# A change to a kernel

A Trainium2 kernel in raw Bass. Each change is traced through the code before it is run; then its result is given, and at the end why.

## The inputs

From the reference program:

~~~python
kernel_name = 'mk_perceiver_d2_seqx_r4_2e2080'
~~~

The reference program's inputs, by name, type and shape:

~~~text
x: float32 [1, 256, 512]
ctx_2048: float32 [1, 4096, 512]
L0_xattn_Wq: float32 [512, 512]
L0_xattn_Wk: float32 [512, 512]
L0_xattn_Wv: float32 [512, 512]
L0_attn_Wq: float32 [512, 512]
L0_attn_bq: float32 [512]
L0_attn_Bq: float32 [16, 512]
L0_attn_Aq: float32 [512, 16]
L0_attn_Wk: float32 [512, 512]
L0_attn_bk: float32 [512]
L0_attn_Bk: float32 [16, 512]
L0_attn_Ak: float32 [512, 16]
L0_attn_Wv: float32 [512, 512]
L0_attn_bv: float32 [512]
L0_attn_Bv: float32 [16, 512]
L0_attn_Av: float32 [512, 16]
L0_attn_Wo: float32 [512, 512]
L0_attn_bo: float32 [512]
L0_attn_Bo: float32 [16, 512]
L0_attn_Ao: float32 [512, 16]
L0_ffn_gate_w: float32 [16, 512]
L0_ffn_w_gate: float32 [16, 512, 352]
L0_ffn_w_up: float32 [16, 512, 352]
L0_ffn_w_down: float32 [16, 352, 512]
L0_ffn_ws_gate: float32 [512, 704]
L0_ffn_ws_up: float32 [512, 704]
L0_ffn_ws_down: float32 [704, 512]
L1_xattn_wq: float32 [512, 512]
L1_xattn_bq: float32 [512]
L1_xattn_wkv: float32 [1024, 512]
L1_xattn_bkv: float32 [1024]
L1_xattn_wp: float32 [512, 512]
L1_xattn_bp: float32 [512]
L1_attn_wq: float32 [512, 512]
L1_attn_wk: float32 [512, 128]
L1_attn_wv: float32 [512, 128]
L1_attn_wo: float32 [512, 512]
L1_ffn_wg: float32 [32, 512]
L1_ffn_w1: float32 [32, 512, 192]
L1_ffn_v1: float32 [32, 512, 192]
L1_ffn_w2: float32 [32, 192, 512]
~~~

## The kernel

This version passes the check below. Parts that the changes do not touch are left out, as marked.

~~~python
from contextlib import ExitStack
import concourse.bass as bass
import numpy as np
from concourse import mybir
F32 = mybir.dt.float32
F32R = mybir.dt.float32r
F16 = mybir.dt.float16
BF16 = mybir.dt.bfloat16
I32 = mybir.dt.int32
ALU = mybir.AluOpType
ACT = mybir.ActivationFunctionType
AX = mybir.AxisListType.X
P = 128
D = 512
NC = D // P
# ... lines 16 to 18 left out
MT = M // P
# ... lines 20 to 136 left out
XH = 32
# ... lines 138 to 166 left out
def stage_cross0(nc, g, A):
    with ExitStack() as ctx:
# ... lines 169 to 172 left out
        HH, HP, HG = XH // 2, XH // 4, XH // 8
        HW = HH * XHD
        STEPS = 2 * MT
        SLOTS = 4
# ... lines 177 to 181 left out
        ctx_raw = sb("ctx_raw", [P, SLOTS, NC * P], F32)
        ctx_loaded = [sem(f"ctx_loaded{n}") for n in range(SLOTS)]
# ... lines 184 to 203 left out
        ctx_hi = sb("ctx_hi", [P, SLOTS, NC * P], F32R)
        ctx_lo = sb("ctx_lo", [P, SLOTS, NC * P], F32R)
# ... lines 206 to 210 left out
        k_raw = sb("k_raw", [P, SLOTS, HW], F32)
# ... lines 212 to 215 left out
        probs = [sb("probs", [P, HG, 4 * L], F32), w_raw]
# ... lines 217 to 222 left out
        (ctx_hi_ready, ctx_split, consts_ready, k_projected, v_projected, k_squared, k_copied, k_step, k_scaled,
         k_stacked, vals_ready, scores_ready, probs_ready, pv_done, acc_taken) = (
             sem(n) for n in (
                 "ctx_hi_ready", "ctx_split", "consts_ready", "k_projected", "v_projected", "k_squared", "k_copied",
                 "k_step", "k_scaled", "k_stacked", "vals_ready", "scores_ready",
                 "probs_ready", "pv_done", "acc_taken"))
# ... lines 229 to 238 left out
        k_part, v_part = kv_bank[:, 0:HW], spare_bank[:, HW:2 * HW]
        def turns(eng, body, rounds=MT // SLOTS - 1):
            for half in range(2):
                at = half * MT
                body(at, 0, at)
                with eng.Fori(0, rounds) as i:
                    for u in range(SLOTS):
                        body(4 * i + at + 1 + u, (1 + u) % SLOTS, at + 1)
                for n in range(at + 1 + SLOTS * rounds, at + MT):
                    body(n, n % SLOTS, n)
        def half_of(n):
            return n // MT
        with nc.Block() as block:
            @block.sync
            def _(sp):
# ... lines 254 to 260 left out
                def load_next(n, s, at):
                    row = (n + SLOTS) % MT if isinstance(n, int) else n + SLOTS - (MT if at >= MT else 0)
                    sp.wait_ge(ctx_split, n + 1)
                    load_context(sp, s, row)
                for n in range(1, SLOTS):
# ... lines 266 to 271 left out
                for n in range(2, SLOTS):
# ... lines 273 to 277 left out
                def body(n, s, at):
                    if at + 2 * SLOTS < STEPS:
                        load_next(n + SLOTS, s, at)
                    if EARLY_LOADS <= at < EARLY_LOADS + NC:
                        load_early(at - EARLY_LOADS)
                    if at + 2 < STEPS:
                        turn(n + 2, (s + 2) % SLOTS, at + 2)
                turns(sp, body, MT // SLOTS - 3)
            @block.gpsimd
            def _(pool):
                pool.memset(vals[:, :, :, XHD:XHD + 1], 1.0).then_inc(consts_ready, 1)
            @block.tensor
            def _(pe):
                def project(s, c, out, at):
                    a = [b[:, s, c * P:(c + 1) * P] for b in (ctx_hi, ctx_lo)]
                    w = [b[:, c, at:at + HW] for b in (w_hi, w_lo)]
                    return product3(pe, out, a, w, c == 0, c == NC - 1)
                def keys(n, s, half, out):
                    pe.wait_ge(ctx_split, n + 1)
                    for c in range(NC):
                        if isinstance(n, int) and n == 0:
                            pe.wait_ge(w_split, c + 1)
                        last = project(s, c, out, half * D)
                    last.then_inc(k_projected, 1)
                def values(s, half, out, cs=range(NC)):
                    for c in cs:
                        last = project(s, c, out, half * D + HW)
                        if c == NC - 1:
                            last.then_inc(v_projected, 1)
                def score(n, s, half, grp):
                    pe.wait_ge(probs_ready, 4 * n + grp + 1)
                    for b in range(2):
                        for a in range(2):
                            rows = slice(64 * a, 64 * a + 64)
                            last = pe.matmul(s_bank[2 * (grp % 2) + a][:, b * L:(b + 1) * L],
                                             keysT[rows, s % 2, 2 * grp + b, :],
                                             q_rows[rows, half * HP + 2 * grp + b, :], start=True, stop=True)
                    last.then_inc(scores_ready, 1)
                def weigh(n, s, grp):
                    pe.wait_ge(probs_ready, 4 * n + grp + 1 + 2)
                    for q in range(4):
                        at = (q % 2) * 2 * L + (q // 2) * L
                        last = pe.matmul(acc[grp // 2][32 * q:32 * q + XHD + 1, (grp % 2) * L:(grp % 2 + 1) * L],
                                         vals[:, s % 2, 4 * grp + q, :], probs[s % 2][:, grp, at:at + L],
                                         start=False, stop=False, skip_group_check=True)
                    last.then_inc(pv_done, 1)
                def clear():
                    for b in acc:
                        pe.matmul(b, g.zeros[:, 0:P], g.zeros[:, :], start=True, stop=False, skip_group_check=True)
                pe.wait_ge(wq_loaded, 16)
                for t in range(NT):
                    for c in range(NC):
                        last = pe.matmul(s_bank[t], g.xnT[:, c, t * P:(t + 1) * P], wq[:, c, :],
                                         start=(c == 0), stop=(c == NC - 1))
                    last.then_inc(q_projected, 1)
                keys(0, 0, 0, k_part)
                keys(1, 1, 0, spare_bank[:, 0:HW])
                values(0, 0, spare_bank[:, HW:2 * HW])
                pe.wait_ge(k_copied, 1)
                keys(2, 2, 0, k_part)
                pe.wait_ge(q_stacked, 1)
                for p in range(XP):
                    o16 = (acc + s_bank[2:4])[p // 4].bitcast(F16)
                    for t in range(NT):
                        last = pe.transpose(o16[:, (p % 4) * L + t * P:(p % 4) * L + (t + 1) * P],
                                            q_stack[:, t, 2 * p:2 * p + 2, :, :].rearrange("p h s d -> p (h s d)"),
                                            g.ident16[:, :])
                    if p % 4 == 3:
                        last.then_inc(q_turned, 1)
                pe.wait_ge(q_placed, 4)
                clear()
                pe.wait_ge(consts_ready, 1)
                def body(n, s, at):
                    half = half_of(at)
                    pe.wait_ge(keys_turned[s % 2], 8 * (n - s % 2) + 16)
                    for grp in (0, 1):
                        score(n, s, half, grp)
                    if at + 3 < STEPS:
                        pe.wait_ge(k_copied, n + 3)
                        if at + 3 == MT:
                            pe.wait_ge(w_split, 2 * NC)
# ... lines 359 to 365 stand in the diff
                        for grp in (2, 3):
                            weigh(n - 1, (s + 3) % SLOTS, grp)
                    if at == MT:
                        pe.wait_ge(acc_taken, 2)
# ... lines 370 to 377 stand in the diff
            @block.scalar
            def _(act):
                def round_w(half, c):
                    act.wait_ge(w_loaded[half][c], 16)
                    cols = slice(half * D, (half + 1) * D)
                    act.activation(w_hi[:, c, cols], w_raw[:, c, cols], ACT.Copy).then_inc(w_rounded, 1)
                def take_keys(n, s, src):
                    act.wait_ge(k_projected, n + 1)
                    act.activation(sq[:, s % 2, :], src, ACT.Square).then_inc(k_squared, 1)
                    act.activation(k_raw[:, s, :], src, ACT.Copy).then_inc(k_copied, 1)
                def take_values(n, s, src):
                    act.wait_ge(v_projected, n + 1)
                    act.activation(vals[:, s % 2, :, 0:XHD], heads_of(src, XHD), ACT.Copy).then_inc(vals_ready, 1)
                act.sem_inc(probs_ready, 2)
                for c in range(NC):
                    round_w(0, c)
                for t in range(NT):
                    act.wait_ge(q_projected, t + 1)
                    act.activation(q_sq[:, t, :], s_bank[t], ACT.Square).then_inc(q_squared, 1)
                take_keys(0, 0, k_part)
                act.wait_ge(v_projected, 1)
                take_keys(1, 1, spare_bank[:, 0:HW])
                take_values(0, 0, spare_bank[:, HW:2 * HW])
                for c in range(NC):
                    round_w(1, c)
                for b in (0, 2):
                    act.wait_ge(q_turned, b + 1)
                    act.activation(q_rows[:, 4 * b:4 * b + 4, :].rearrange("p a n -> p (a n)"),
                                   (acc + s_bank[2:4])[b].bitcast(F16), ACT.Copy).then_inc(q_placed, 1)
                act.wait_ge(k_step, 1)
                take_keys(2, 2, k_part)
                def body(n, s, at):
                    def exps(grp):
                        act.wait_ge(scores_ready, 4 * n + grp + 1)
                        if at:
                            act.wait_ge(pv_done, 4 * n + grp - 3)
                        act.activation(probs[s % 2][:, grp, :],
                                       g.psum[:, 2 + 2 * (grp % 2):4 + 2 * (grp % 2), :].rearrange("p b n -> p (b n)"),
                                       ACT.Exp).then_inc(probs_ready, 1)
                    if at == 1:
                        act.wait_ge(w_split, 2 * NC)
                    exps(0)
                    exps(1)
                    if at == MT:
                        act.wait_ge(pv_done, 4 * MT + HG)
                        act.activation(oT[:, 0:2, :].rearrange("p a n -> p (a n)"), acc[0],
                                       ACT.Copy).then_inc(acc_taken, 1)
                    if at + 3 < STEPS:
                        if s % 2:
                            act.wait_ge(k_step, 6 * n + 7)
                        take_keys(n + 3, (s + 3) % SLOTS, k_part)
                    exps(2)
                    exps(3)
                    if at + 1 < STEPS:
                        take_values(n + 1, s + 1, v_part)
                turns(act, body)
            @block.vector
            def _(dve):
                def split_ctx(n, s):
                    dve.wait_ge(ctx_loaded[s], 16 * (n // 4 + 1) if isinstance(n, int) else n * 4 + 16 - 4 * s)
                    dve.tensor_copy(ctx_hi[:, s, :], ctx_raw[:, s, :]).then_inc(ctx_hi_ready, 1)
                    dve.wait_ge(ctx_hi_ready, n + 1)
                    dve.tensor_tensor(ctx_lo[:, s, :], ctx_raw[:, s, :], ctx_hi[:, s, :].bitcast(F32),
                                      ALU.subtract).then_inc(ctx_split, 1)
                def split_w(half, c):
                    dve.wait_ge(w_rounded, NC * half + c + 1)
                    cols = slice(half * D, (half + 1) * D)
                    dve.tensor_tensor(w_lo[:, c, cols], w_raw[:, c, cols], w_hi[:, c, cols].bitcast(F32),
                                      ALU.subtract).then_inc(w_split, 1)
                def norm_two(n):
                    count = n * (K_STEPS // 2)
                    dve.wait_ge(k_squared, n + 2)
                    dve.tensor_reduce(ss[:, :], sq[:, :, :].rearrange("p a (h d) -> p (a h) d", d=XHD), AX,
                                      ALU.add).then_inc(k_step, 1)
                    dve.wait_ge(k_step, count + 1)
                    dve.tensor_scalar(ms[:, :], ss[:, :], 1.0 / XHD, RMS_EPS, ALU.mult, ALU.add).then_inc(k_step, 1)
                    dve.wait_ge(k_step, count + 2)
                    rsqrt(dve, rs[:, :], ms[:, :], rs_tmp[:, :], k_step, count + 2)
                def stack(n, s):
                    scale = rs[:, (s % 2) * HH:(s % 2 + 1) * HH].unsqueeze(2).to_broadcast([P, HH, XHD])
                    raw3, k3 = heads_of(k_raw[:, s, :], XHD), heads_of(kn[:, :], XHD)
                    dve.wait_ge(k_copied, n + 1)
                    now = k_stack[:, s % 2, :, :, :]
                    if not (isinstance(n, int) and n < 2):
                        dve.wait_ge(keys_turned[s % 2], 8 * (n - s % 2))
                    dve.tensor_tensor(now[:, :, 0, :], raw3, scale, ALU.mult).then_inc(k_scaled, 1)
                    dve.tensor_tensor(k3, raw3, scale, ALU.mult).then_inc(k_scaled, 1)
                    dve.wait_ge(k_scaled, 3 * n + 2)
                    dve.tensor_tensor(now[:, :, 2, :], k3, now[:, :, 0, :],
                                      ALU.subtract).then_inc(k_scaled, 1)
                    dve.wait_ge(k_scaled, 3 * n + 3)
                    dve.tensor_copy(now[:, :, 1::2, :], now[:, :, 0::2, :]).then_inc(k_stacked, 1)
                dve.sem_inc(pv_done, HG)
                split_ctx(0, 0)
                for c in range(NC):
                    split_w(0, c)
                split_ctx(1, 1)
                split_ctx(2, 2)
                for t in range(NT):
                    dve.wait_ge(q_squared, t + 1)
                    dve.tensor_reduce(q_ss[:, t * XH:(t + 1) * XH], heads_of(q_sq[:, t, :], XHD), AX,
                                      ALU.add).then_inc(q_step, 1)
                dve.wait_ge(q_step, NT)
                dve.tensor_scalar(q_ss[:, :], q_ss[:, :], XHD * RMS_EPS, None, ALU.add).then_inc(q_step, 1)
                dve.wait_ge(q_step, NT + 1)
                rsqrt(dve, q_rs[:, :], q_ss[:, :], q_tmp[:, :], q_step, NT + 1)
                count = NT + 1 + RSQRT_STEPS
                for t in range(NT):
                    scale = q_rs[:, t * XH:(t + 1) * XH].unsqueeze(2).to_broadcast([P, XH, XHD])
                    raw3 = heads_of(s_bank[t], XHD)
                    dve.tensor_tensor(q_stack[:, t, :, 0, :], raw3, scale, ALU.mult).then_inc(q_step, 1)
                    dve.tensor_tensor(heads_of(qn[:, t, :], XHD), raw3, scale, ALU.mult).then_inc(q_step, 1)
                for t in range(NT):
                    dve.wait_ge(q_step, count + 2 * NT)
                    dve.tensor_tensor(q_stack[:, t, :, 1, :], heads_of(qn[:, t, :], XHD), q_stack[:, t, :, 0, :],
                                      ALU.subtract).then_inc(q_step, 1)
                dve.wait_ge(q_step, count + 3 * NT)
                dve.tensor_copy(q_stack[:, :, :, 2:4, :].rearrange("p t h s d -> p (t h) (s d)"),
                                q_stack[:, :, :, 0:2, :].rearrange("p t h s d -> p (t h) (s d)")
                                ).then_inc(q_stacked, 1)
                norm_two(0)
                stack(0, 0)
                stack(1, 1)
                for b in (1, 3):
                    dve.wait_ge(q_turned, b + 1)
                    dve.tensor_copy(q_rows[:, 4 * b:4 * b + 4, :].rearrange("p a n -> p (a n)"),
                                    (acc + s_bank[2:4])[b].bitcast(F16)).then_inc(q_placed, 1)
                split_ctx(3, 3)
                def early(k):
                    i, step = k // 5, k % 5
                    if step == 0:
                        for m in range(NC):
                            dve.wait_ge(early_loaded[NC * i + m], 16)
                    w = (g.x1_wq, g.x1_wp)[i]
                    grid_step(dve, step, [w[:, m, :] for m in range(NC)], e_grid[:, i, :], e_per_grid[:, i, :],
                              early_grid, i * GRID_STEPS[-1] * NC)
                def body(n, s, at):
                    if at + 4 < STEPS:
                        dve.wait_ge(v_projected, n + 1)
                        split_ctx(n + 4, s)
                    if at == MT:
                        dve.wait_ge(pv_done, 4 * MT + HG)
                        dve.tensor_copy(oT[:, 2:4, :].rearrange("p a n -> p (a n)"), acc[1]).then_inc(acc_taken, 1)
                    if s % 2 == 0 and at + 3 < STEPS:
                        norm_two(n + 2)
                    if at + 2 < STEPS:
                        stack(n + 2, (s + 2) % SLOTS)
# ... lines 525 to 529 left out
                turns(dve, body, MT // SLOTS - 2)
# ... lines 531 to 563 left out
def attention_core(nc, g, tag, pairs, scale, q_of, k_of, pv_of, mask, outT):
    LAG, TAKE_LAG, S_BANKS, SLOTS = 4, 2, 4, 5
    items = pairs * NT
    with ExitStack() as ctx:
# ... lines 568 to 571 left out
        masked = sb("masked", [P, SLOTS, 2, L], F32) if mask is not None else None
        probs = sb("probs", [P, SLOTS, 2, L], F32)
# ... lines 574 to 578 left out
        (scores_ready, masked_ready, peak_ready, shift_ready, exps_ready, inverse_ready, probs_a_ready, probs_b_ready, turned,
         probsT_ready, pv_done) = (sem(n) for n in ("scores_ready", "masked_ready", "peak_ready", "shift_ready",
                                                    "exps_ready", "inverse_ready", "probs_a_ready", "probs_b_ready", "turned",
                                                    "probsT_ready", "pv_done"))
        with nc.Block() as block:
            @block.tensor
            def _(pe):
                def turn(i):
# ... lines 587 to 590 left out
                    for kt in range(NT):
                        for a in range(2):
                            n = kt * 2 + a
                            last = pe.transpose(g.bank[4 + i % 2][:, n * P:(n + 1) * P],
                                                probs[:, i % SLOTS, a, kt * P:(kt + 1) * P], g.ident[:, :])
                    last.then_inc(turned, 1)
                def values(p):
                    pe.wait_ge(probsT_ready, NT * p + NT)
                    for v, a, kt, o, start in pv_of(p):
                        last = pe.matmul(o, v, probsT[:, p % 2, kt, a, :], start=start, stop=True,
                                         skip_group_check=True)
                    last.then_inc(pv_done, 1)
                for i in range(items + LAG + 1):
# ... lines 604 to 611 left out
                    if n >= 0 and n % 2:
                        values(n // 2)
            @block.vector
            def _(dve):
                def scores_of(i):
                    return g.bank[i % S_BANKS][:, :].rearrange("p (a k) -> p a k", a=2)
                def hide(i):
                    dve.wait_ge(scores_ready, i + 1)
                    if i >= SLOTS:
                        dve.wait_ge(exps_ready, 2 * (i - SLOTS) + 2)
                    dve.tensor_tensor(masked[:, i % SLOTS, :, :], scores_of(i),
                                      mask[:, i % 2, :].unsqueeze(1).to_broadcast([P, 2, L]),
                                      ALU.add).then_inc(masked_ready, 1)
                def find_peak(i):
# ... lines 626 to 628 left out
                    else:
                        dve.wait_ge(masked_ready, i + 1)
                        s = masked[:, i % SLOTS, :, :]
# ... lines 632 to 638 left out
                def divide(i):
                    dve.wait_ge(inverse_ready, i + 1)
                    dve.tensor_scalar(probs[:, i % SLOTS, 1, :], probs[:, i % SLOTS, 1, :],
# ... lines 642 to 654 left out
                dve.wait_ge(pv_done, pairs)
                dve.tensor_copy(outT[:, 0:2, :].rearrange("p c n -> p (c n)"), g.bank[6][:, :])
            @block.gpsimd
            def _(pool):
                for i in range(items):
                    pool.wait_ge(inverse_ready, i + 1)
                    pool.tensor_scalar(probs[:, i % SLOTS, 0, :], probs[:, i % SLOTS, 0, :],
                                       inverse[:, i, 0:1], None, ALU.mult).then_inc(probs_a_ready, 1)
            @block.scalar
            def _(act):
                def exps(i):
                    act.wait_ge(shift_ready, i + 1)
                    if i >= SLOTS:
                        act.wait_ge(turned, i - SLOTS + 1)
                    for a in range(2):
                        s = (masked[:, i % SLOTS, a, :] if mask is not None
                             else g.bank[i % S_BANKS][:, a * L:(a + 1) * L])
                        act.activation(probs[:, i % SLOTS, a, :], s, ACT.Exp, bias=shift[:, i, a:a + 1],
                                       scale=scale, accum_out=total[:, i, a:a + 1]).then_inc(exps_ready, 1)
                def take(i):
                    p, t = i // 2, i % 2
                    act.wait_ge(turned, i + 1)
                    if p >= 2:
                        act.wait_ge(pv_done, p - 1)
# ... lines 679 to 686 left out
                act.wait_ge(pv_done, pairs)
# ... lines 688 to 832 left out
def stage_attn1(nc, g, A):
    with ExitStack() as ctx:
# ... lines 835 to 857 left out
        (wq_loaded, wk_loaded, wv_loaded, wo_loaded, k_cleared, mask_cleared, mask_cut, mask_made, v_cleared,
         k_done, k_taken, k_stored, k_placed, q_done, q_taken, q_placed, v_done, v_taken, tops_ready, tops_read, peak_turned,
         peak_taken, peak_placed, scores_ready, probs_ready, pv_done, inverted, divided, out_done) = (
             sem(n) for n in (
# ... lines 862 to 864 left out
                 "scores_ready", "probs_ready", "pv_done", "inverted", "divided", "out_done"))
# ... lines 866 to 872 left out
        with nc.Block() as block:
# ... lines 874 to 912 left out
            def _(pe):
# ... lines 914 to 942 left out
                def weigh(n):
# ... lines 944 to 953 left out
                    last.then_inc(pv_done, 1)
# ... lines 955 to 1006 left out
            def _(dve):
# ... lines 1008 to 1020 left out
                for p in range(PAIRS):
                    dve.wait_ge(pv_done, 2 * p + 2)
# ... lines 1023 to 1030 left out
            def _(act):
# ... lines 1032 to 1042 left out
                for n in range(B_KV):
                    act.wait_ge(scores_ready, n + 1)
                    if n >= 2:
                        act.wait_ge(pv_done, n - 1)
# ... lines 1047 to 1050 left out
def grid_step(dve, step, tiles, grid, per_grid, done, count):
    def col(a, i):
        return a[:, i:i + 1]
    T = range(len(tiles))
# ... lines 1055 to 1079 left out
def stage_cross1(nc, g, A):
    with ExitStack() as ctx:
# ... lines 1082 to 1094 left out
        with ExitStack() as c2:
# ... lines 1096 to 1133 left out
            CHUNKS, UNITS, STEPS, BANKS = MT // 4, 4, 4, 4
# ... lines 1135 to 1383 left out
        with ExitStack() as c4:
            RING, LAG, BANKS = Y_PAIRS, 4, 4
            probs = sb("probs", [P, Y_PAIRS, 2 * L], F32, c4)
            warm = sb("warm", [P, 1], F32, c4)
            s_ready, probs_ready, pv_done, added = (
                sem(n) for n in ("s_ready", "probs_ready", "pv_done", "added"))
# ... lines 1390 to 1397 left out
            with nc.Block() as block:
# ... lines 1399 to 1426 left out
                def _(act):
                    def body(T, v, first, prep):
                        for p in range(0, Y_PAIRS, 2):
                            n = 8 * T + p
                            act.wait_ge(s_ready, n + 2)
                            act.wait_ge(pv_done, n + 2)
# ... lines 1433 to 1440 left out
                def _(pe):
# ... lines 1442 to 1449 left out
                    def values(T, v, p):
                        for a in range(2):
                            h = 2 * p + a
                            grp, q = h // 4, h % 4
                            last = pe.matmul(g.bank[4 + grp // 2][32 * q:32 * q + 32, (grp % 2) * L:(grp % 2 + 1) * L],
                                             vals[:, T, h * Y_HD:(h + 1) * Y_HD], probs[:, p, a * L:(a + 1) * L],
                                             start=False, stop=False, skip_group_check=True)
                        if p in pe_sums(v):
                            last = add_up(p, probs)
                        last.then_inc(pv_done, 1)
                    def body(T, v, first, prep):
# ... lines 1461 to 1463 left out
                        for p in range(0, Y_PAIRS, LAG):
# ... lines 1465 to 1475 left out
                            if p >= LAG or not first:
                                pe.wait_ge(probs_ready, n + BANKS)
                                for b in range(LAG):
                                    if p >= LAG:
                                        values(T, v, p + b - LAG)
                                    else:
                                        values(T - 1, v - 1, p + b - LAG + Y_PAIRS)
                    pe.sem_inc(pv_done, RING)
# ... lines 1484 to 1486 left out
                    for p in range(Y_PAIRS - LAG, Y_PAIRS):
                        values(MT - 1, 3, p)
# ... lines 1489 to 2210 left out
~~~

## The check

Each version is built for the chip and then run in the instruction-level simulator with its race detector on. The run must end, and the outputs must be finite and agree with the reference within bounds. A version can fail by a data race, a semaphore race, a deadlock, NaN or inf, wrong values, a read of memory that it has not written, or a refusal by the build. The simulator fills memory that was never written with NaN and refuses most reads of bytes that still belong to an earlier tile.

## Change 1, to the kernel above

~~~diff
--- before.py
+++ after.py
@@ -359,7 +359,7 @@
                         keys(n + 3, (s + 3) % SLOTS, half_of(at + 3), k_part)
                     pe.wait_ge(vals_ready, n + 1)
                     if at + 1 < STEPS:
-                        values((s + 1) % SLOTS, half_of(at + 1), v_part, range(NC // 2))
+                        values((s + 1) % SLOTS, half_of(at + 1), v_part, range(NC))
                     for grp in (2, 3):
                         score(n, s, half, grp)
                     if at:
@@ -370,8 +370,6 @@
                         clear()
                     for grp in (0, 1):
                         weigh(n, s, grp)
-                    if at + 1 < STEPS:
-                        values((s + 1) % SLOTS, half_of(at + 1), v_part, range(NC // 2, NC))
                 turns(pe, body)
                 for grp in (2, 3):
                     weigh(STEPS - 1, (STEPS - 1) % SLOTS, grp)
~~~

### Trace

1. The diff, in order.
 - Hunk 1: the `values` call for step n+1 that stands before `score(n, s, half, 2)` goes from chunks `range(NC // 2)` (0, 1) to `range(NC)` (0 to 3). It touches `v_part` (`spare_bank[:, HW:2 * HW]`), reads of `ctx_hi`/`ctx_lo` slot (s+1)%4, and the increment of `v_projected`.
 - Hunk 2: the later call for chunks 2 and 3, after `weigh(n, s, 0/1)`, is removed. No wait goes with it.

2. Constants: XH=32, so HH=16, HG=4, NC=4, SLOTS=4. `values` increments `v_projected` only at `c == NC - 1`. Each step still increments once, and values(m) still brings it to m+1. Counts are unchanged; only the place moves.

3. Are the operands of chunks 2 and 3 ready at the earlier place? values(1) in body 0 reads ctx slot 1. `keys(1, 1, ...)` already waited `ctx_split` 2 and read all four chunks. For the second half, `if at + 3 == MT: pe.wait_ge(w_split, 2 * NC)` precedes it. The operands are present.

4. Is `v_part` free? `pe.wait_ge(vals_ready, n + 1)` stands before the call: ACT has copied values(n) out. The old chunk 0 relied on the same wait for the same bytes, and the next write into this region again waits for vals_ready n+2. This part is ordered, and the accumulation group is now contiguous.

5. DVE uses `dve.wait_ge(v_projected, n + 1)` before `split_ctx(n + 4, s)`, which rewrites slot s. Value n+1 means values(n) is finished; keys(n) came before it on PE, and the Trainium skill's TensorE page states that matmuls complete in program order. The ctx slot is free.

6. A cycle? The earlier matmuls wait on nothing new. At `at == MT`, PE does values, score 2 and 3, weigh(MT-1, 2/3), then `wait_ge(acc_taken, 2)`. ACT and DVE wait pv_done 4*MT+4, which weigh(MT-1, 3) brings: HG + 4*(MT-1) + 4 = 4*MT+4. No cycle arises.

7. Who else hears `v_projected`? ACT: `act.wait_ge(v_projected, n + 1)`, then it writes `vals[:, s % 2, :, 0:XHD]`. `vals` has two slots. In body n ACT calls `take_values(n + 1, s + 1, v_part)`, overwriting slot (n+1)%2, which holds the values of step n-1.

8. Who reads that slot last? `weigh(n - 1, (s + 3) % SLOTS, grp)` for grp 2 and 3, in PE body n, after score(n, 2/3). It reads heads `4 * grp + q`, that is 8 to 15, and ACT writes all 16 heads.

9. Before the change, chunk 3 of values(n+1) came after those weighs on PE, so `v_projected` n+2 implied they had finished. Now it fires before score(n, 2). Does another ACT wait cover the read?
 - Trip n=1: exps(2) waits scores_ready 7 and pv_done 4+2-3=3; exps(3) waits scores_ready 8 and pv_done 4. The initial `dve.sem_inc(pv_done, HG)` already gives 4. Score(1, 3), which brings scores_ready to 8, is issued before weigh(0, 2).
 - take_keys(4) waits k_projected 5 and k_step 13; both come from work before these weighs: keys(4) precedes the values call, and the norm chain depends on squared keys.
 - take_values(2) waits v_projected 3, now given before score(1, 2).
 - The read weigh(0, 3) brings pv_done to 8. Nothing on ACT waits for more than 4 here.

10. Middle trip n=10: weigh(9, 3) brings pv_done to 4+36+4=44, while exps(3) waits 40+3-3=40, which is weigh(8, 3). The one wait that would cover it is `at == MT` (4*MT+4), and that serves a single trip. On the last trip `if at + 1 < STEPS` skips take_values. The gap exists in nearly every trip.

11. The opposite direction: weigh(n-1, 3) waits probs_ready 4(n-1)+3+1+2=4n+2, brought by exps(n-1, 3). It does not wait on take_values(n+1) either. So ACT's write and PE's read of the same `vals` bytes are unordered. Time usually favours the read, since ACT must first finish exps(3), but duration is not a semaphore. The Trainium skill's overview warns that engines run independently and that unsynchronised access to the same memory is a hazard.

12. Weighing: `v_part`, the ctx slots, the counts and deadlock all close. The missing edge from weigh(n-1, 2/3) to take_values(n+1) exists on every schedule, first at n=1. Wrong values would need the write actually to overtake the read, so the forecast is that the race detector reports first, on `vals`.

Verdict before the run: it fails with a data race (chance of passing: 4 in 100).

### Result

The version failed with a data race.

~~~text
RaceCondition: Single-core race (core 0)
WRITE(x0_vals) without proper synchronization with prior op READ(x0_vals) which is PE instruction #187, but this WRITE is only synchronized with PE instructions through #186.
Prior Instruction I-717 :  PE Matmult wait:S[x0_probs_ready]>=R[PE_tmp_714] out=[dt.float32@psum_set+512:[[4096, 17], [1, 256]]] in=[dt.float32@x0_probs_set+2048:[[4096, 128], [1, 256]], dt.float32@x0_vals_set+136:[[544, 128], [1, 17]]] start_tensor_calc=False stop_tensor_calc=False tile_size=(128, 32) tile_position=(0, 0) 
Current Instruction I-1911 : ACT Activation wait:S[x0_v_projected]>=R[Activation_tmp_1908] out=[dt.float32@x0_vals_set:[[544, 128], [17, 16], [1, 16]]] in=[dt.float32@psum_set+3840:[[4096, 128], [1, 256]], 0, 1, 0] func=ActivationFunctionType.Copy  update:S[x0_vals_ready]++1
~~~

## Trying a fix

Step 9 found this: the READ at `x0_vals_set+136` is head 8 of slot 0, `weigh(0, 2)`, PE #187; the WRITE is `take_values(2)`. ACT's waits reach only #186. The copy needs `weigh(n - 1, 3)`, whose increment brings `pv_done` to 4 + 4n.

~~~diff
--- before.py
+++ after.py
@@ -428,4 +428,5 @@
                     exps(3)
                     if at + 1 < STEPS:
+                        act.wait_ge(pv_done, 4 * n + HG)
                         take_values(n + 1, s + 1, v_part)
                 turns(act, body)
~~~

The wait orders ACT's copy after every read of the old `vals` slot. In body 0 it asks only for the initial HG. Later, `weigh(n - 1, 3)` needs `score(n, 3)`, which needs `exps(n, 1)`, and `exps(n - 1, 3)`; both precede the new wait on ACT, so no cycle arises. At MT, `acc_taken` also comes earlier. The remaining risk is a left-out line, such as the body of SP's `turn`, that relied on the later `v_projected`. Chance of passing: 91 in 100.

The patched version passed the check.

The pass confirms that the added wait supplies the missing edge and creates no deadlock; the patched version was not run on a chip. It cures the fault and keeps both hunks of the change. The copy of values n+1 can no longer overlap `weigh(n - 1, ..., 2/3)`, an overlap the passing kernel did not have either. The pass also reports no fault from the left-out `turn` that the forecast named as a risk.

## Why change 1 failed

The rule that decides the case is that the last read of a slot has to be ordered before the write that reuses it. The message and the Trainium skill's overview, which calls unsynchronised access to the same memory a real hazard, both carry it, so a chip is exposed too; whether the write overtakes the read there is not run. Before the change, chunk 3 followed these reads on PE, so its increment also released the slot.

The trace in hindsight. The forecast was right. Steps 7 to 9 decided it. The recounts hold: `pv_done` 3 and 4 waited at n=1, 8 after `weigh(0, 3)`, 44 against 40 at n=10, `probs_ready` 4n+2. Step 9's remark on `k_step` 13 leans on the left-out `K_STEPS`. The message confirms the buffer and the pair of operations; it prints no trip number, but its slot 0 and group 2 fit the trip n=1. The pass of the patched version leaves no fault reported in what steps 3 to 6 closed: `v_part`, the ctx slots and deadlock.

To carry over. When a producer's last piece, the one carrying the increment, is moved ahead of other work on an in-order engine, list what that increment also released by its position, and check that each overwrite of a reused slot that leaned on it is still ordered after the last read of that slot.
